# A change to a kernel

A Trainium2 kernel in raw Bass. Each change is traced through the code before it is run; then its result is given, and at the end why.

## The inputs

From the reference program:

~~~python
kernel_name = 'mk_decoder_preln_d2_seqx_r8_6e50c3'
~~~

The reference program's inputs, by name, type and shape:

~~~text
x: float32 [2, 256, 512]
ctx_4096: float32 [2, 512, 512]
L0_attn_wq: float32 [512, 512]
L0_attn_wk: float32 [512, 16]
L0_attn_wv: float32 [512, 16]
L0_attn_wo: float32 [512, 512]
L0_xattn_x1_scale: float32 [1]
L0_xattn_x1_zp: float32 [1]
L0_xattn_x2_scale: float32 [1]
L0_xattn_x2_zp: float32 [1]
L0_ffn_W_base: float32 [512, 512]
L0_ffn_b_base: float32 [512]
L0_ffn_W_router: float32 [8, 512]
L0_ffn_A: float32 [8, 16, 512]
L0_ffn_B: float32 [8, 512, 16]
L1_attn_wq: float32 [512, 512]
L1_attn_bq: float32 [512]
L1_attn_wk: float32 [512, 512]
L1_attn_bk: float32 [512]
L1_attn_wv: float32 [512, 512]
L1_attn_bv: float32 [512]
L1_attn_wl: float32 [512, 512]
L1_attn_bl: float32 [512]
L1_xattn_Wq: float32 [1536, 512]
L1_xattn_Wk: float32 [384, 512]
L1_xattn_Wv: float32 [384, 512]
L1_xattn_Wo: float32 [512, 1536]
L1_ffn_W_org: float32 [512, 512]
L1_ffn_lora_down: float32 [8, 512, 64]
L1_ffn_lora_up: float32 [8, 64, 512]
L1_ffn_lora_keys: float32 [8, 128]
L1_ffn_Wq: float32 [128, 512]
~~~

## The kernel

This version passes the check below. Parts that the changes do not touch are left out, as marked.

~~~python
from contextlib import ExitStack
import math
import concourse.bass as bass
from concourse import mybir
F32 = mybir.dt.float32
F32R = mybir.dt.float32r
BF16 = mybir.dt.bfloat16
ALU = mybir.AluOpType
ACT = mybir.ActivationFunctionType
AX = mybir.AxisListType.X
D = 512
B = 2
T = 256
P = 128
NI = T // P
C = D // P
NH, HD = 32, 16
NG = P // 4
KV, GQ, XD = 4, 4, 96
CTX = 512
SX = CTX + T
E0, R0 = 8, 16
E1, R1 = 8, 64
EPS = 1e-5
BIG = 2.0 ** 100
ROUND = 12582912.0
SX_SCALE = 1.0 / math.sqrt(XD)
ITEMS = [("wq0", 4, 512, 0), ("wkv0", 4, 32, 1), ("ctxn0", 4, 512, None), ("ctxn1", 4, 512, None), ("wo0", 4, 512, 2),
# ... lines 29 to 31 left out
ITEMS += [(f"{n}{kv}", r, c, (2 + 2 * kv + j) % 3) for kv in range(KV) for j, (n, r, c) in enumerate([("wxq", 4, 384), ("wxo", 3, 512)])]
ITEMS += [("wdown", 4, 512, 1), ("worg", 4, 512, 2), ("wup", 4, 512, 0)]
ITEM = {name: k for k, (name, _, _, _) in enumerate(ITEMS)}
SCHEDULE = [("w", "wq0"), ("w", "wkv0"), ("ln", 0, 0), ("qkv0", 0), ("ln", 0, 1), ("qkv0", 1), ("ctxq", 0), ("ctxq", 1),
            ("w", "wo0"), ("smax0", 0), ("mrow0", 0), ("w", "wbase"), ("w", "wexp"),
            ("att0", 0, 1), ("mrow0", 1), ("out0", 0), ("ln", 1, 0), ("att0", 1, None), ("quant", 0), ("out0", 1),
            ("w", "wexpb"), ("ln", 1, 1), ("ln", 2, 0), ("quant", 1), ("ffn0", 0), ("ln", 2, 1), ("ln", 3, 0), ("ffn0", 1),
            ("w", "wq1"), ("w", "wk1"), ("w", "wv1"), ("qkv1", 0), ("ln", 3, 1), ("qkv1", 1), ("load1", 0), ("load1", 1),
            ("w", "wxk"), ("w", "wxv"), ("w", "ctxt0"),
# ... lines 41 to 69 left out
def program(nc, dram, out, counts, schedule):
    found, total, sems = {}, {}, {}
    ctx = ExitStack()
    def semaphore(kind):
        if kind not in sems:
            sems[kind] = ctx.enter_context(nc.semaphore(kind))
        return sems[kind]
    def ev(kind, *key, by=1):
        total[kind] = total.get(kind, 0) + by
        found[(kind, *key)] = total[kind]
        return semaphore(kind), by
    def on(kind, *key):
        return semaphore(kind), counts.get((kind, *key), 1)
    def so_far(kind):
        return semaphore(kind), total[kind]
    place, banks_of = {}, {}
    def bank(pe, ring, key, *drains):
        n = banks_of.get(id(ring), 0)
        banks_of[id(ring)] = n + 1
        tile, readers = ring[n % len(ring)]
        for reader in readers:
            pe.wait_ge(*on(*reader))
        readers[:] = drains
        place[key] = tile
        return tile
    with ctx:
        def sb(name, shape, dt=F32):
            return ctx.enter_context(nc.sbuf_tensor(name, shape, dt))
        X = sb("X", [P, B * NI, D])
        H = sb("H", [P, NI, D])
        HH = sb("HH", [P, B, C, T], F32R)
        HL = sb("HL", [P, B, C, T], F32R)
        STK = sb("STK", [P, 16384], F32R)
        STAGE = [sb(f"stage{n}", [P, 2048]) for n in range(2)]
        WH = [sb(f"WH{n}", [P, 2048], F32R) for n in range(3)]
        WL = [sb(f"WL{n}", [P, 2048], F32R) for n in range(3)]
        PT = [sb(f"PT{n}", [P, 1536]) for n in range(2)]
        VX = sb("VX", [P, 5184])
        SG = sb("SG", [P, 2048], F32R)
        ON = sb("ON", [P, 1024])
        KS0 = sb("KS0", [P, B, T], F32R)
        KL0 = sb("KL0", [HD, B, T], F32R)
        V0 = sb("V0", [P, B, NI, HD + 1])
        MT = sb("MT", [NH, T], F32R)
        MX = sb("MX", [P, B, NI, NH])
        DIAG = sb("DIAG", [P, 2, 512], BF16)
        ident = sb("ident", [P, P])
        negid = sb("negid", [P, P])
        identb = sb("identb", [P, P], BF16)
        onesb = sb("onesb", [P, P], BF16)
        mask_s = sb("mask_s", [P, P], BF16)
        mask_t = sb("mask_t", [P, P], BF16)
        rows_a = sb("rows_a", [4, P])
        rows_b = sb("rows_b", [4, P])
        tri = sb("tri", [P, E0, E0])
# ... lines 125 to 127 left out
        rstd = sb("rstd", [P, NI])
        minushalf = sb("minushalf", [P, NI])
        sc = sb("sc", [P, 16])
        biases = sb("biases", [P, 3, C])
        rden = sb("rden", [P, NH])
# ... lines 133 to 137 left out
        ringA = [(ctx.enter_context(nc.psum_tensor(f"psA{n}", [P, 512], F32)), []) for n in range(5)]
        ringB = [(ctx.enter_context(nc.psum_tensor(f"psB{n}", [P, 512], F32)), []) for n in range(3)]
        def q2n(b):
            return VX[:, b * 1024:(b + 1) * 1024].bitcast(BF16).rearrange("p (c n) -> p c n", c=C)
        def corr(b):
            return VX[:, 2048 + b * 512:2560 + b * 512]
        bias0 = VX[:, 3072:3584]
        def q1t(b):
            return VX[:, 3584 + b * 512:4096 + b * 512].bitcast(BF16).rearrange("p (c t) -> p c t", c=C)
        q1n = VX[:, 4608:5120].bitcast(BF16).rearrange("p (i n) -> p i n", i=NI)
        VP = VX[:, 0:NG * 17].rearrange("p (g d) -> p g d", d=17)
        OTS = VX[:, 1088:1088 + 4096].rearrange("p (h t) -> p h t", t=P)
        def vx(b):
            return VX[:, b * 2328:(b + 1) * 2328].rearrange("p (s k d) -> p s k d", s=6, k=KV)
        def qs0(b):
            return STK[:, b * 8192:(b + 1) * 8192].rearrange("p (h t) -> p h t", h=NH)
        def st1(u, what):
            o = (u % 2) * 8192 + what * 4096
            return STK[:, o:o + 4096].rearrange("p (h t) -> p h t", h=NH)
        def group(u, what, rows, g):
            o = (u % 2) * 8192 + what * 4096 + g
            return STK[rows, o:o + 32 * 127 + 1:32].bitcast(F32)
        def kx(b, half):
            o = b * 6144 + half * 3072
            return STK[:, o:o + 3072].rearrange("p (k s) -> p k s", k=KV)
        def qx(n, half):
            o = 12288 + (n % 2) * 2048 + half * 1024
            return STK[:, o:o + 1024].rearrange("p (h t) -> p h t", h=GQ)
        sg4 = SG[:, :].rearrange("p (s m t) -> p s m t", s=2, m=C)
        sg1 = SG[:, :].rearrange("p (s m t) -> p s m t", s=4, m=C)
        sg3 = SG[:, 0:1536].rearrange("p (s c t) -> p s c t", s=2, c=3)
        sgh = SG[:, 0:512].rearrange("p (s t) -> p s t", s=2)
        expand = ON[0:1, 0:D]
        def item(name):
            _, r, c, slot = ITEMS[ITEM[name]]
            return tuple(w[slot][:, 0:r * c].rearrange("p (r c) -> p r c", r=r) for w in (WH, WL))
        def plain(ap):
            return ap.bitcast(F32)
        last_use = {"wq0": ("p_v0", 1), "wkv0": ("p_v0", 1), "wo0": ("p_y", "out0", 1, 1), "wbase": ("p_y", "ffn0", 1, 1),
# ... lines 177 to 181 left out
            last_use[f"wxo{kv}"] = ("p_y", "out4", kv, 1, 1)
        scratch0 = nc.dram_tensor("scratch0", (B, 2, D, T), F32, kind="Internal").ap()
        scratch1 = nc.dram_tensor("scratch1", (B, 3, D, T), F32, kind="Internal").ap()
        scratch2 = nc.dram_tensor("scratch2", (B * NI, D, P), F32, kind="Internal").ap()
        proj1 = [v.rearrange("p (m t) -> p m t", m=C) for v in (H[:, :, :].rearrange("p i d -> p (i d)"), ON[:, :], PT[1][:, 0:1024])]
        block = ctx.enter_context(nc.Block())
        @block.tensor
        def _(pe):
            def split_mm(o, sh, sl, mh, ml, first, last):
                pe.matmul(o, sh, mh, start=first, stop=False)
                pe.matmul(o, sh, ml, start=False, stop=False)
                return pe.matmul(o, sl, mh, start=False, stop=last)
            def scores0(pe, b, n):
                if n == 0:
                    pe.wait_ge(*on(f"d_q0_{b}"))
                    pe.wait_ge(*on(f"d_k0_{b}"))
                i, g = (0, n) if n < 8 else (1, n - 8)
                per = 4 // (i + 1)
                t = bank(pe, ringA, ("s0", b, n), ("m0", b, n))
                tv = t[:, :].rearrange("p (h k) -> p h k", h=per)
                pe.matmul(tv[:, :, i * P:(i + 1) * P], identb[:, :], mask_s[:, :].unsqueeze(1).broadcast_to([P, per, P]),
                          start=True, stop=False, skip_group_check=True)
                for j in range(per):
                    last = pe.matmul(tv[:, j, :], qs0(b)[0:48, g * per + j, i * P:(i + 1) * P], KS0[0:48, b, 0:(i + 1) * P],
                                     start=False, stop=True, skip_group_check=True)
                last.then_inc(*ev("p_s0", b, n))
            def scores1(pe, u, g4):
                if g4 == 0:
                    pe.wait_ge(*on(f"d_l1_{u % 2}", u))
                t = bank(pe, ringA, ("s1", u, g4), ("m1", u, g4))
                for j in range(4):
                    g = 4 * g4 + j
                    last = pe.matmul(t[:, j * P:(j + 1) * P], group(u, 0, slice(0, 20), g), group(u, 1, slice(0, 20), g), start=True, stop=True)
                last.then_inc(*ev("p_s1", u, g4))
            def turn1(pe, u):
                t = bank(pe, ringA, ("v1", u), ("vp", u))
                for g in range(NG):
                    last = pe.transpose(t[:, g * HD:(g + 1) * HD], group(u, 0, slice(64, 80), g), ident[64:80, 64:80])
                last.then_inc(*ev("p_v1", u))
            def scores4(pe, kv, b, n):
                i, h, j = n // 8, n // 2 % 4, n % 2
                if n == 0:
                    pe.wait_ge(*on("q4_low", kv, b, 1))
                    pe.wait_ge(*on("kx_low", "kvlat", b, KV - 1))
                t = bank(pe, ringA, ("s4", kv, b, n), ("m4", kv, b, n))
                pe.matmul(t[:, 0:384], qx(2 * kv + b, 0)[0:XD, h, i * P:(i + 1) * P], kx(b, 0)[0:XD, kv, j * 384:(j + 1) * 384],
                          start=True, stop=True).then_inc(*ev("p_s4", kv, b, n))
            def values0(pe, b, g):
                pt = PT[g % 2]
                pe.wait_ge(*on("e0", b, g, 2))
                if g % 2 == 0:
                    t = bank(pe, ringB, ("o0", b, g // 2), ("on0", b, g // 2))
                else:
                    t = place[("o0", b, g // 2)]
                tv = t[:, 0:272].rearrange("p (i h d) -> p i h d", i=NI, h=8)
                for j in range(4):
                    hh = (g % 2) * 4 + j
                    early = pt[:, 0:1024].rearrange("p (h q) -> p h q", h=4)
                    late = pt[:, 1024:1536].rearrange("p (h q) -> p h q", h=4)
                    pe.matmul(tv[:, 0, hh, :], early[:, j, 0:P], V0[:, b, 0, :], start=True, stop=True)
                    pe.matmul(tv[:, 1, hh, :], early[:, j, P:T], V0[:, b, 0, :], start=True, stop=False)
                    last = pe.matmul(tv[:, 1, hh, :], late[:, j, :], V0[:, b, 1, :], start=False, stop=True)
                last.then_inc(*ev("p_o0", b, g))
            pe.wait_ge(*on("consts"))
            for step in schedule:
                what, *k = step
                if what == "ln":
# ... lines 249 to 261 left out
                elif what == "qkv0":
                    b, = k
                    pe.wait_ge(*on("h_low", 0, b, NI - 1))
                    wh, wl = (pe.wait_ge(*on("split", "wq0")), item("wq0"))[1]
                    for mp in range(2):
                        t = bank(pe, ringA, ("q0", b, mp), ("q0_low", b, mp))
# ... lines 268 to 280 left out
                    for i in range(NI):
                        for c in range(C):
                            last = split_mm(t[:, i * HD:(i + 1) * HD], HH[:, b, c, i * P:(i + 1) * P], HL[:, b, c, i * P:(i + 1) * P],
                                            wh[:, c, HD:2 * HD], wl[:, c, HD:2 * HD], c == 0, c == C - 1)
                    last.then_inc(*ev("p_v0", b))
                elif what == "smax0":
                    b, = k
# ... lines 288 to 294 left out
                        last = pe.transpose(t[0:NH, i * P:(i + 1) * P], MX[:, b, i, :], ident[:, :])
                    last.then_inc(*ev("p_mr0", b))
                elif what == "att0":
                    b, other = k
                    pe.wait_ge(*on(f"d_m0_{b}"))
                    pe.wait_ge(*on("v0_out", b))
                    for g in range(NH // 4):
                        if other is not None:
                            for n in range(3 * g, 3 * g + 3):
                                scores0(pe, other, n)
                        for j in range(2):
# ... lines 306 to 309 left out
                            pe.matmul(tv, KS0[0:49, b, 0:P], qs0(b)[0:49, g * 4 + j * 2:g * 4 + j * 2 + 2, :],
                                      start=False, stop=True, skip_group_check=True).then_inc(*ev("p_t0", b, g, j))
                        t = bank(pe, ringA, ("t0", b, g, 2), ("e0", b, g, 2))
                        tv = t[:, :].rearrange("p (h q) -> p h q", h=4)
                        pe.matmul(tv, identb[:, :], mask_t[:, :].unsqueeze(1).broadcast_to([P, 4, P]),
                                  start=True, stop=False, skip_group_check=True)
                        pe.matmul(tv, KS0[0:49, b, P:T], qs0(b)[0:49, g * 4:g * 4 + 4, P:T],
                                  start=False, stop=True, skip_group_check=True).then_inc(*ev("p_t0", b, g, 2))
                        if g >= 1:
                            values0(pe, b, g - 1)
                    values0(pe, b, NH // 4 - 1)
                elif what == "out0":
                    b, = k
                    for i in range(NI):
                        pe.wait_ge(*on("on0", b, NH // 8 - 1))
                        t = bank(pe, ringA, ("ot0", b, i), ("ot0_low", b, i))
                        for c in range(C):
                            last = pe.transpose(t[:, c * P:(c + 1) * P], ON[:, i * D + c * P:i * D + (c + 1) * P], ident[:, :])
                        last.then_inc(*ev("p_ot0", b, i))
                    pe.wait_ge(*on("split", "wo0"))
                    wh, wl = item("wo0")
                    for i in range(NI):
                        pe.wait_ge(*on("ot0_low", b, i))
                        t = bank(pe, ringA, ("y", "out0", b, i), ("x", "out0", b, i))
                        for c in range(C):
                            last = split_mm(t[:, :], HH[:, b, c, i * P:(i + 1) * P], HL[:, b, c, i * P:(i + 1) * P],
                                            wh[:, c, :], wl[:, c, :], c == 0, c == C - 1)
                        last.then_inc(*ev("p_y", "out0", b, i))
                elif what == "ctxq":
                    b, = k
# ... lines 340 to 493 left out
                    def values4(h):
                        pt = PT[h % 2][:, :].rearrange("p (s q) -> p s q", q=T)
                        pe.wait_ge(*on("e4", kv, b, h, 2))
                        for i in range(NI):
                            for st in range(6):
                                last = pe.matmul(os[i][:, h * (XD + 1):(h + 1) * (XD + 1)], pt[:, st, i * P:(i + 1) * P], vx(b)[:, st, kv, :],
                                                 start=st == 0, stop=st == 5)
                        last.then_inc(*ev("p_o4", kv, b, h))
# ... lines 502 to 581 left out
        def _(act):
            def turned1(act, u):
                act.wait_ge(*on("p_v1", u))
                if u:
                    act.wait_ge(*on("p_o1", u - 1, 7))
                act.wait_ge(*on("vp_ones"))
                act.activation(VP[:, :, 0:HD], place[("v1", u)][:, :].rearrange("p (g d) -> p g d", d=HD), ACT.Copy).then_inc(*ev("vp", u))
            def outs1(act, u, g4):
                act.wait_ge(*on("p_o1", u, g4))
                if g4 == 0 and u:
                    act.wait_ge(*on("d_o1", u - 1))
                act.activation(OTS[0:17, :, :].rearrange("p h (j g) -> p g h j", j=4)[:, 4 * g4:4 * g4 + 4, :, :],
                               place[("o1", u, g4)][0:17, :].rearrange("p (g h j) -> p g h j", g=4, h=NH), ACT.Copy).then_inc(*ev("ots", u, g4))
            for step in schedule:
# ... lines 596 to 605 left out
                elif what == "ln":
                    s, b = k
                    for i in range(NI):
                        act.wait_ge(*on("p_hT", s, b, i))
                        t = place[("hT", s, b, i)]
                        if s == 1:
                            act.activation(q1t(b)[:, :, i * P:(i + 1) * P], t[:, 0:256].bitcast(BF16).rearrange("p (c t) -> p c t", c=C),
                                           ACT.Copy).then_inc(*ev("q1T", b, i))
                        else:
                            act.activation(HH[:, b, :, i * P:(i + 1) * P], t[:, :].rearrange("p (c t) -> p c t", c=C),
                                           ACT.Copy).then_inc(*ev("h_high", s, b, i))
                elif what == "qkv0":
                    b, = k
                    if b:
                        act.wait_ge(*on("d_w0_0"))
                    for mp in range(2):
                        act.wait_ge(*on("p_q0", b, mp))
                        act.activation(sg4[:, 0, 2 * mp:2 * mp + 2, :], place[("q0", b, mp)][:, :].rearrange("p (m t) -> p m t", m=2),
                                       ACT.Copy).then_inc(*ev("q0_high", b, mp))
                    act.wait_ge(*on("p_k0", b))
                    act.wait_ge(*on("consts_v"))
                    act.activation(KS0[0:HD, b, :], place[("k0", b)][0:HD, 0:T], ACT.Copy).then_inc(*ev("k0_high", b))
                elif what == "mrow0":
                    b, = k
                    act.wait_ge(*on("p_mr0", b))
                    if b:
                        act.wait_ge(*on("d_m0_0"))
                    act.activation(MT[:, :], place[("mr0", b)][0:NH, 0:T], ACT.Copy, scale=-1.0).then_inc(*ev("mrow0", b))
                elif what == "att0":
                    b, other = k
                    for g in range(NH // 4):
                        if g >= 2:
                            act.wait_ge(*on("p_o0", b, g - 2))
                        elif b:
                            act.wait_ge(*on("p_o0", b - 1, 6 + g))
                        for j in range(3):
                            act.wait_ge(*on("p_t0", b, g, j))
                            act.activation(PT[g % 2][:, j * 512:(j + 1) * 512], place[("t0", b, g, j)][:, :], ACT.Exp,
                                           scale=0.25).then_inc(*ev("e0", b, g, j))
                elif what == "out0":
                    b, = k
                    for i in range(NI):
                        act.wait_ge(*on("p_ot0", b, i))
                        act.activation(HH[:, b, :, i * P:(i + 1) * P], place[("ot0", b, i)][:, :].rearrange("p (c t) -> p c t", c=C),
                                       ACT.Copy).then_inc(*ev("ot0_high", b, i))
                elif what == "ffn0":
                    b, = k
                    act.wait_ge(*on("lmm", b))
                    act.activation(rt[:, :, 1, :], rt[:, :, 0, :], ACT.Exp).then_inc(*ev("lexp", b))
                    act.wait_ge(*on("p_hwt", b))
                    act.activation(sgh[:, 0, :], place[("hwt", b)][:, 0:T], ACT.Copy).then_inc(*ev("hwt_high", b))
                elif what == "smax1":
                    turned1(act, k[0])
# ... lines 659 to 734 left out
        def _(dve):
            def link(ins):
                ins.then_inc(*ev("v_step"))
                dve.wait_ge(semaphore("v_step"), total["v_step"])
            def maxima0(dve, b, n):
                i, g = (0, n) if n < 8 else (1, n - 8)
                per = 4 // (i + 1)
                dve.wait_ge(*on("p_s0", b, n))
                dve.tensor_reduce(MX[:, b, i, g * per:(g + 1) * per], place[("s0", b, n)][:, :].rearrange("p (h k) -> p h k", h=per),
                                  AX, ALU.max).then_inc(*ev("m0", b, n))
            def maxima1(dve, u, g4):
                dve.wait_ge(*on("p_s1", u, g4))
                dve.tensor_reduce(mx1[:, (u % 2) * 32 + 4 * g4:(u % 2) * 32 + 4 * g4 + 4], place[("s1", u, g4)][:, :].rearrange("p (g k) -> p g k", g=4),
                                  AX, ALU.max).then_inc(*ev("m1", u, g4))
            def maxima4(dve, kv, b):
                if kv or b:
                    dve.wait_ge(*on("p_mr4", *UNITS4[2 * kv + b - 1]))
                for n in range(16):
                    dve.wait_ge(*on("p_s4", kv, b, n))
                    dve.tensor_reduce(small[:, n:n + 1], place[("s4", kv, b, n)][:, 0:384], AX, ALU.max).then_inc(*ev("m4", kv, b, n))
                dve.wait_ge(*on("m4", kv, b, 15))
                dve.tensor_reduce(small[:, 16:24], small[:, 0:16].rearrange("p (g j) -> p g j", j=2), AX, ALU.max).then_inc(*ev("m4s", kv, b))
            mx1 = MX[:, :, :, :].rearrange("p b i h -> p (b i h)")
            def low(o, t, high, key):
                dve.tensor_tensor(out=o, in0=t, in1=plain(high), op=ALU.subtract).then_inc(*ev(*key))
            dve.memset(V0[:, :, :, HD:HD + 1], 1.0)
            dve.memset(onesb[:, :], 1.0)
            dve.memset(plain(KS0[:, :, :]), 1.0).then_inc(*ev("consts_v"))
            dve.wait_ge(*on("d_sc"))
            link(dve.reciprocal(sc[:, 4:5], sc[:, 0:1]))
# ... lines 765 to 771 left out
            for step in schedule:
                what, *k = step
                if what == "ln":
# ... lines 775 to 780 left out
                    if s or b:
                        dve.wait_ge(*so_far("h"))
                    if s == 3 and b == 1:
                        dve.wait_ge(*on("d_w1_0", 2))
# ... lines 785 to 805 left out
                    else:
# ... lines 807 to 814 left out
                        if s == 5:
                            link(dve.tensor_tensor(out=small[:, 32:36], in0=small[:, 24:28], in1=small[:, 28:32], op=ALU.add))
                            dve.tensor_scalar(small[:, 32:36], small[:, 32:36], 1.0 / T, None, ALU.mult).then_inc(*ev("mean", b))
                elif what == "qkv0":
                    b, = k
# ... lines 820 to 825 left out
                    low(KL0[:, b, :], place[("k0", b)][0:HD, 0:T], KS0[0:HD, b, :], ("k0_low", b))
                    dve.wait_ge(*on("p_v0", b))
                    dve.tensor_copy(V0[:, b, :, 0:HD], place[("v0", b)][:, 0:2 * HD].rearrange("p (i d) -> p i d", i=NI)).then_inc(*ev("v0_out", b))
                elif what == "smax0":
                    b, = k
                    for n in range(24):
                        maxima0(dve, b, n)
                elif what == "att0":
                    b, other = k
                    def maxima(q):
                        if other is not None:
                            for n in range(3 * q, 3 * q + 3):
                                maxima0(dve, other, n)
                    maxima(0)
                    for g in range(NH // 8):
                        maxima(2 * g + 1)
                        if g < NH // 8 - 1:
                            maxima(2 * g + 2)
                        dve.wait_ge(*on("p_o0", b, 2 * g + 1))
                        tv = place[("o0", b, g)][:, 0:272].rearrange("p (i h d) -> p i h d", i=NI, h=8)
                        if b or g:
                            dve.wait_ge(*so_far("on0"))
                        link(dve.reciprocal(rden[:, 0:16].rearrange("p (i h) -> p i h", i=NI), tv[:, :, :, HD]))
                        if b and g == 0:
                            dve.wait_ge(*on("p_ot0", 0, NI - 1))
                        for i in range(NI):
                            ins = dve.tensor_tensor(out=ON[:, i * D + g * P:i * D + (g + 1) * P].rearrange("p (h d) -> p h d", d=HD), in0=tv[:, i, :, 0:HD],
                                                    in1=rden[:, i * 8:(i + 1) * 8].unsqueeze(2).broadcast_to([P, 8, HD]), op=ALU.mult)
                        ins.then_inc(*ev("on0", b, g))
                elif what == "out0":
                    b, = k
                    for i in range(NI):
                        dve.wait_ge(*on("ot0_high", b, i))
                        low(HL[:, b, :, i * P:(i + 1) * P], place[("ot0", b, i)][:, :].rearrange("p (c t) -> p c t", c=C),
                            HH[:, b, :, i * P:(i + 1) * P], ("ot0_low", b, i))
                    for i in range(NI):
                        dve.wait_ge(*on("p_y", "out0", b, i))
                        x = X[:, 2 * b + i, :]
                        dve.tensor_tensor(out=x, in0=place[("y", "out0", b, i)][:, :], in1=x, op=ALU.add).then_inc(*ev("x", "out0", b, i))
                    dve.wait_ge(*on("x", "out0", b, NI - 1))
                elif what == "ctxq":
                    b, = k
# ... lines 868 to 874 left out
                    dve.wait_ge(*on("p_cs", b))
                    dve.tensor_scalar(corr(b), place[("cs", b)][:, :], sc[:, 9:10], sc[:, 10:11], ALU.mult, ALU.add).then_inc(*ev("corr", b))
                elif what == "quant":
                    b, = k
                    for i in range(NI):
                        dve.wait_ge(*on("p_y", "quant", b, i))
                        x = X[:, 2 * b + i, :]
                        dve.tensor_scalar(H[:, i, :], place[("y", "quant", b, i)][:, :], small[:, 2 * b + i:2 * b + i + 1], sc[:, 8:9],
# ... lines 883 to 948 left out
                    def diag(g4):
                        if g4 >= 2:
                            dve.wait_ge(*on("p_t1", u, g4 - 2))
                        elif u:
                            dve.wait_ge(*on("p_t1", u - 1, 6 + g4))
                        m = mx1[:, (u % 2) * 32 + 4 * g4:(u % 2) * 32 + 4 * g4 + 4]
                        dve.tensor_tensor(out=DIAG[:, g4 % 2, :].rearrange("p (g k) -> p g k", g=4), in0=negid[:, :].unsqueeze(1).broadcast_to([P, 4, P]),
                                          in1=m.unsqueeze(2).broadcast_to([P, 4, P]), op=ALU.mult).then_inc(*ev("diag", u, g4))
# ... lines 957 to 1020 left out
                elif what == "ffn1a":
# ... lines 1022 to 1035 left out
                    for m in range(C):
# ... lines 1037 to 1039 left out
                        if m % 2:
                            ins.then_inc(*ev("dn_low", b, m // 2))
                elif what == "ffn1b":
                    b, = k
# ... lines 1044 to 1049 left out
        def _(pool):
            def load(n):
                if n >= len(ITEMS):
                    return
                name, r, c, _ = ITEMS[n]
                if n >= 2:
                    before, _, _, slot = ITEMS[n - 2]
                    pool.wait_ge(*(on("q2", int(before[-1])) if slot is None else on("split", before)))
                pool.dma_start(STAGE[n % 2][:, 0:r * c].rearrange("p (r c) -> p r c", r=r),
                               dram[name].rearrange("(r p) c -> p r c", p=P)).then_inc(*ev(f"d_stage{n % 2}", name, by=16))
            load(0)
            load(1)
            pool.memset(ident[:, :], 0.0)
            pool.memset(negid[:, :], 0.0)
            pool.memset(identb[:, :], 0.0)
            pool.memset(mask_s[:, :], 0.0)
            pool.memset(mask_t[:, :], 0.0)
            pool.memset(rows_a[:, :], 0.0)
            pool.memset(rows_b[:, :], -BIG)
            pool.memset(tri[:, :, :], 1.0)
            pool.memset(minushalf[:, :], -0.5).then_inc(*ev("zeros"))
            pool.wait_ge(*on("zeros"))
            for m, fill in ((ident, 1.0), (negid, -1.0), (identb, 1.0)):
                pool.affine_select(out=m[:, :], in_=m[:, :], compare_op=ALU.not_equal, fill=fill, base=0, pattern=[[-1, P]], channel_multiplier=1)
            pool.affine_select(out=mask_s[:, :], in_=mask_s[:, :], compare_op=ALU.is_ge, fill=-BIG, base=0, pattern=[[-1, P]], channel_multiplier=1)
            pool.affine_select(out=mask_t[:, :], in_=mask_t[:, :], compare_op=ALU.is_ge, fill=-BIG, base=0, pattern=[[1, P]], channel_multiplier=-1)
            for m, fill in ((rows_a, 1.0), (rows_b, 0.0)):
                v = m[:, :].rearrange("p (j g) -> p j g", j=4)
                pool.affine_select(out=v, in_=v, compare_op=ALU.not_equal, fill=fill, base=0, pattern=[[1, 4], [0, 32]], channel_multiplier=-1)
            pool.affine_select(out=tri[:, :, :], in_=tri[:, :, :], compare_op=ALU.is_gt, fill=0.0, base=0,
                               pattern=[[1, E0], [-1, E0]], channel_multiplier=0).then_inc(*ev("consts"))
            loaded = 2
            for step in schedule:
                what, *k = step
                if what == "w":
                    name, = k
                    n = ITEM[name]
                    _, r, c, slot = ITEMS[n]
                    if name == "wq0":
                        pool.wait_ge(*on("consts"))
                    while loaded <= n:
                        load(loaded)
                        loaded += 1
                    before = [m for m in range(n) if ITEMS[m][3] == slot]
                    if before:
                        pool.wait_ge(*on(*last_use[ITEMS[before[-1]][0]]))
                    st = STAGE[n % 2][:, 0:r * c]
                    pool.wait_ge(*on("split_high", name))
                    pool.tensor_tensor(out=WL[slot][:, 0:r * c], in0=st, in1=plain(WH[slot][:, 0:r * c]), op=ALU.subtract).then_inc(*ev("split", name))
                    while loaded <= min(n + 2, len(ITEMS) - 1):
                        load(loaded)
                        loaded += 1
                elif what == "ctxq" and k[0] == 1:
                    pool.wait_ge(*so_far("rstd"))
                    for b in range(B):
                        pool.memset(plain(kx(b, 0)[XD:XD + 1, :, :]), 1.0).then_inc(*ev("kx_ones"))
                        pool.wait_ge(*so_far("kx_ones"))
                elif what == "ln":
                    s, b = k
                    pool.wait_ge(*on("var", s, b))
                    pool.tensor_tensor(out=rstd[:, :], in0=var[:, :], in1=minushalf[:, :], op=ALU.pow).then_inc(*ev("rstd", s, b))
        @block.sync
        def _(sp):
            sp.dma_start(X[:, 0:2, :], dram["x"][0:T, :].rearrange("(i p) d -> p i d", p=P)).then_inc(*ev("d_x0", by=16))
            sp.dma_start(sc[:, 0:4], dram["scales"].partition_broadcast(P)).then_inc(*ev("d_sc", by=16))
            sp.dma_start(X[:, 2:4, :], dram["x"][T:2 * T, :].rearrange("(i p) d -> p i d", p=P)).then_inc(*ev("d_x1", by=16))
            sp.dma_start(biases[:, :, :], dram["biases1"]).then_inc(*ev("d_biases", by=16))
            sp.dma_start(bias0, dram["bias0"].partition_broadcast(P)).then_inc(*ev("d_bias0", by=16))
            sp.dma_start(keys_t[:, :], dram["keys"]).then_inc(*ev("d_mix", by=16))
            sp.dma_start(wqx[:, :, :], dram["wqx"].rearrange("(c p) k -> p c k", p=P)).then_inc(*ev("d_mix", by=16))
            for step in schedule:
                what, *k = step
                if what == "qkv0":
# ... lines 1123 to 1125 left out
                    sp.dma_start(scratch0[b].rearrange("s (m p) t -> p s m t", p=P), plain(SG[:, :]).rearrange("p (s m t) -> p s m t", s=2, m=C)
                                 ).then_inc(*ev(f"d_w0_{b}", by=16))
                    sp.wait_ge(*on("k0_low", b))
                    sp.dma_start(plain(KS0[HD:2 * HD, b, :]), plain(KS0[0:HD, b, :])).then_inc(*ev(f"d_k0_{b}", by=16))
                    sp.dma_start(plain(KS0[2 * HD:3 * HD, b, :]), plain(KL0[:, b, :])).then_inc(*ev(f"d_k0_{b}", by=16))
                    sp.wait_ge(*on(f"d_w0_{b}"))
                    for row, half in enumerate((0, 1, 0)):
                        sp.dma_start(plain(qs0(b)[row * HD:(row + 1) * HD, :, :]), scratch0[b, half].rearrange("(h d) t -> d h t", d=HD)
                                     ).then_inc(*ev(f"d_q0_{b}", by=16))
                elif what == "mrow0":
                    b, = k
                    sp.wait_ge(*on("mrow0", b))
                    sp.dma_start(plain(qs0(b)[48:49, :, :]), plain(MT[:, :])).then_inc(*ev(f"d_m0_{b}", by=16))
                elif what == "qkv1":
                    b, = k
                    for n in range(3):
                        sp.wait_ge(*on("qkv1", b, n, 1))
                        sp.dma_start(scratch1[b, n].rearrange("(m p) t -> p m t", p=P), proj1[n]).then_inc(*ev(f"d_w1_{b}", n, by=16))
                elif what == "load1":
                    u, = k
# ... lines 1146 to 1148 left out
                    if u < 2:
                        sp.wait_ge(*on("p_t0", 1, 7, 2))
                        sp.wait_ge(*on("consts"))
                        sp.dma_start(plain(st1(u, 0)[HD:HD + 4, :, :]), rows_b[:, :].unsqueeze(1).broadcast_to([4, NH, P])).then_inc(*ev(name, u, by=16))
                        sp.dma_start(plain(st1(u, 1)[HD:HD + 4, :, :]), rows_a[:, :].unsqueeze(1).broadcast_to([4, NH, P])).then_inc(*ev(name, u, by=16))
                    else:
                        sp.wait_ge(*on("p_t1", u - 2, 7))
                    for n, to in enumerate((st1(u, 0)[0:HD], st1(u, 1)[0:HD], st1(u, 0)[64:64 + HD])):
                        sp.dma_start(plain(to), scratch1[b, n, :, i * P:(i + 1) * P].rearrange("(h d) t -> d h t", d=HD)).then_inc(*ev(name, u, by=16))
                elif what == "att1":
                    u, other = k
# ... lines 1160 to 1187 left out
def kernel(**inputs):
# ... lines 1189 to 1210 left out
    def build(counts):
        nc = bacc.Bacc("TRN2", target_bir_lowering=False, num_devices=1, dynamic_dma_scratch_size=8192)
        dram = {k: nc.dram_tensor(f"in_{k}", arrays[f"in_{k}"].shape, mybir.dt.from_np(arrays[f"in_{k}"].dtype), kind="ExternalInput").ap() for k in t}
        out = nc.dram_tensor("out_0", (B * T, D), F32, kind="ExternalOutput").ap()
        return nc, program(nc, dram, out, counts, SCHEDULE)
    _, counts = build({})
    nc, _ = build(counts)
# ... lines 1218 to 1220 left out
~~~

## The check

Each version is built for the chip and then run in the instruction-level simulator with its race detector on. The run must end, and the outputs must be finite and agree with the reference within bounds. A version can fail by a data race, a semaphore race, a deadlock, NaN or inf, wrong values, a read of memory that it has not written, or a refusal by the build. The simulator fills memory that was never written with NaN and refuses most reads of bytes that still belong to an earlier tile. The race detector takes semaphore waits and drains, with what follows from them, as order. Queue order serves between TensorE's matmuls and transposes, except in the row-tile case below; on another engine it does not order a compute instruction's write after an earlier compute instruction's read, whatever the distance. It also counts as data races, when nothing orders them, two engines on one PSUM bank and 32-partition quadrant, reads included; two matmuls from different row tiles of one tiling mode into one bank and quadrant; and two Pool instructions in which different Q7 cores both read or both write the same 16 partitions, the cores being counted from each operand's start partition. A wait on an engine's compute instruction covers its earlier compute instructions. Most reads of SBUF or PSUM bytes last written under another tensor's name are refused, padding included.

## Change 1, to the kernel above

~~~diff
--- before.py
+++ after.py
@@ -32,9 +32,10 @@
 ITEMS += [(f"{n}{kv}", r, c, (2 + 2 * kv + j) % 3) for kv in range(KV) for j, (n, r, c) in enumerate([("wxq", 4, 384), ("wxo", 3, 512)])]
 ITEMS += [("wdown", 4, 512, 1), ("worg", 4, 512, 2), ("wup", 4, 512, 0)]
 ITEM = {name: k for k, (name, _, _, _) in enumerate(ITEMS)}
-SCHEDULE = [("w", "wq0"), ("w", "wkv0"), ("ln", 0, 0), ("qkv0", 0), ("ln", 0, 1), ("qkv0", 1), ("ctxq", 0), ("ctxq", 1),
+SCHEDULE = [("ln", 0, 0), ("w", "wq0"), ("w", "wkv0"), ("ln", 0, 1), ("consts",), ("qkv0", 0), ("qkv0", 1), ("ctxq", 0), ("ctxq", 1),
             ("w", "wo0"), ("smax0", 0), ("mrow0", 0), ("w", "wbase"), ("w", "wexp"),
-            ("att0", 0, 1), ("mrow0", 1), ("out0", 0), ("ln", 1, 0), ("att0", 1, None), ("quant", 0), ("out0", 1),
+            ("att0", 0, 1, 0, 8), ("mrow0", 1), ("att0", 1, None, 0, 3), ("out0", 0), ("att0", 1, None, 3, 6), ("ln", 1, 0),
+            ("att0", 1, None, 6, 8), ("quant", 0), ("out0", 1),
             ("w", "wexpb"), ("ln", 1, 1), ("ln", 2, 0), ("quant", 1), ("ffn0", 0), ("ln", 2, 1), ("ln", 3, 0), ("ffn0", 1),
             ("w", "wq1"), ("w", "wk1"), ("w", "wv1"), ("qkv1", 0), ("ln", 3, 1), ("qkv1", 1), ("load1", 0), ("load1", 1),
             ("w", "wxk"), ("w", "wxv"), ("w", "ctxt0"),
@@ -109,7 +110,7 @@
         ON = sb("ON", [P, 1024])
         KS0 = sb("KS0", [P, B, T], F32R)
         KL0 = sb("KL0", [HD, B, T], F32R)
-        V0 = sb("V0", [P, B, NI, HD + 1])
+        V0 = sb("V0", [P, B, NI, 3 * HD])
         MT = sb("MT", [NH, T], F32R)
         MX = sb("MX", [P, B, NI, NH])
         DIAG = sb("DIAG", [P, 2, 512], BF16)
@@ -168,6 +169,8 @@
         sg3 = SG[:, 0:1536].rearrange("p (s c t) -> p s c t", s=2, c=3)
         sgh = SG[:, 0:512].rearrange("p (s t) -> p s t", s=2)
         expand = ON[0:1, 0:D]
+        def ot0(b):
+            return plain(SG[:, b * 1024:(b + 1) * 1024]).rearrange("p (c t) -> p c t", c=C)
         def item(name):
             _, r, c, slot = ITEMS[ITEM[name]]
             return tuple(w[slot][:, 0:r * c].rearrange("p (r c) -> p r c", r=r) for w in (WH, WL))
@@ -182,6 +185,7 @@
             last_use[f"wxo{kv}"] = ("p_y", "out4", kv, 1, 1)
         scratch0 = nc.dram_tensor("scratch0", (B, 2, D, T), F32, kind="Internal").ap()
         scratch1 = nc.dram_tensor("scratch1", (B, 3, D, T), F32, kind="Internal").ap()
+        scratch3 = nc.dram_tensor("scratch3", (B, D, T), F32, kind="Internal").ap()
         scratch2 = nc.dram_tensor("scratch2", (B * NI, D, P), F32, kind="Internal").ap()
         proj1 = [v.rearrange("p (m t) -> p m t", m=C) for v in (H[:, :, :].rearrange("p i d -> p (i d)"), ON[:, :], PT[1][:, 0:1024])]
         block = ctx.enter_context(nc.Block())
@@ -193,6 +197,7 @@
                 return pe.matmul(o, sl, mh, start=False, stop=last)
             def scores0(pe, b, n):
                 if n == 0:
+                    pe.wait_ge(*on("consts"))
                     pe.wait_ge(*on(f"d_q0_{b}"))
                     pe.wait_ge(*on(f"d_k0_{b}"))
                 i, g = (0, n) if n < 8 else (1, n - 8)
@@ -229,20 +234,13 @@
             def values0(pe, b, g):
                 pt = PT[g % 2]
                 pe.wait_ge(*on("e0", b, g, 2))
-                if g % 2 == 0:
-                    t = bank(pe, ringB, ("o0", b, g // 2), ("on0", b, g // 2))
-                else:
-                    t = place[("o0", b, g // 2)]
-                tv = t[:, 0:272].rearrange("p (i h d) -> p i h d", i=NI, h=8)
-                for j in range(4):
-                    hh = (g % 2) * 4 + j
-                    early = pt[:, 0:1024].rearrange("p (h q) -> p h q", h=4)
-                    late = pt[:, 1024:1536].rearrange("p (h q) -> p h q", h=4)
-                    pe.matmul(tv[:, 0, hh, :], early[:, j, 0:P], V0[:, b, 0, :], start=True, stop=True)
-                    pe.matmul(tv[:, 1, hh, :], early[:, j, P:T], V0[:, b, 0, :], start=True, stop=False)
-                    last = pe.matmul(tv[:, 1, hh, :], late[:, j, :], V0[:, b, 1, :], start=False, stop=True)
-                last.then_inc(*ev("p_o0", b, g))
-            pe.wait_ge(*on("consts"))
+                for j in range(2):
+                    t = bank(pe, ringB, ("o0", b, g, j), ("on0", b, g, j))
+                    tv = t[0:3 * HD, :].rearrange("p (h q) -> p h q", h=2)
+                    late = pt[:, 1024 + j * T:1024 + (j + 1) * T].rearrange("p (h q) -> p h q", h=2)
+                    pe.matmul(t[0:3 * HD, :], V0[:, b, 0, :], pt[:, j * 512:(j + 1) * 512], start=True, stop=False, skip_group_check=True)
+                    pe.matmul(tv[:, :, P:T], V0[:, b, 1, :], late, start=False, stop=True, skip_group_check=True).then_inc(*ev("p_o0", b, g, j))
+            pe.wait_ge(*on("ident"))
             for step in schedule:
                 what, *k = step
                 if what == "ln":
@@ -295,10 +293,10 @@
                         last = pe.transpose(t[0:NH, i * P:(i + 1) * P], MX[:, b, i, :], ident[:, :])
                     last.then_inc(*ev("p_mr0", b))
                 elif what == "att0":
-                    b, other = k
+                    b, other, g0, g1 = k
                     pe.wait_ge(*on(f"d_m0_{b}"))
                     pe.wait_ge(*on("v0_out", b))
-                    for g in range(NH // 4):
+                    for g in range(g0, g1):
                         if other is not None:
                             for n in range(3 * g, 3 * g + 3):
                                 scores0(pe, other, n)
@@ -317,15 +315,10 @@
                                   start=False, stop=True, skip_group_check=True).then_inc(*ev("p_t0", b, g, 2))
                         if g >= 1:
                             values0(pe, b, g - 1)
-                    values0(pe, b, NH // 4 - 1)
+                    if g1 == NH // 4:
+                        values0(pe, b, g1 - 1)
                 elif what == "out0":
                     b, = k
-                    for i in range(NI):
-                        pe.wait_ge(*on("on0", b, NH // 8 - 1))
-                        t = bank(pe, ringA, ("ot0", b, i), ("ot0_low", b, i))
-                        for c in range(C):
-                            last = pe.transpose(t[:, c * P:(c + 1) * P], ON[:, i * D + c * P:i * D + (c + 1) * P], ident[:, :])
-                        last.then_inc(*ev("p_ot0", b, i))
                     pe.wait_ge(*on("split", "wo0"))
                     wh, wl = item("wo0")
                     for i in range(NI):
@@ -632,22 +625,22 @@
                         act.wait_ge(*on("d_m0_0"))
                     act.activation(MT[:, :], place[("mr0", b)][0:NH, 0:T], ACT.Copy, scale=-1.0).then_inc(*ev("mrow0", b))
                 elif what == "att0":
-                    b, other = k
-                    for g in range(NH // 4):
+                    b, other, g0, g1 = k
+                    for g in range(g0, g1):
                         if g >= 2:
-                            act.wait_ge(*on("p_o0", b, g - 2))
+                            act.wait_ge(*on("p_o0", b, g - 2, 1))
                         elif b:
-                            act.wait_ge(*on("p_o0", b - 1, 6 + g))
+                            act.wait_ge(*on("p_o0", b - 1, 6 + g, 1))
                         for j in range(3):
                             act.wait_ge(*on("p_t0", b, g, j))
                             act.activation(PT[g % 2][:, j * 512:(j + 1) * 512], place[("t0", b, g, j)][:, :], ACT.Exp,
                                            scale=0.25).then_inc(*ev("e0", b, g, j))
                 elif what == "out0":
                     b, = k
-                    for i in range(NI):
-                        act.wait_ge(*on("p_ot0", b, i))
-                        act.activation(HH[:, b, :, i * P:(i + 1) * P], place[("ot0", b, i)][:, :].rearrange("p (c t) -> p c t", c=C),
-                                       ACT.Copy).then_inc(*ev("ot0_high", b, i))
+                    act.wait_ge(*on("d_ot0", b))
+                    act.wait_ge(*on("p_v0", b))
+                    for i in range(NI):
+                        act.activation(HH[:, b, :, i * P:(i + 1) * P], ot0(b)[:, :, i * P:(i + 1) * P], ACT.Copy).then_inc(*ev("ot0_high", b, i))
                 elif what == "ffn0":
                     b, = k
                     act.wait_ge(*on("lmm", b))
@@ -757,7 +750,8 @@
             mx1 = MX[:, :, :, :].rearrange("p b i h -> p (b i h)")
             def low(o, t, high, key):
                 dve.tensor_tensor(out=o, in0=t, in1=plain(high), op=ALU.subtract).then_inc(*ev(*key))
-            dve.memset(V0[:, :, :, HD:HD + 1], 1.0)
+            dve.memset(V0[:, :, :, HD:2 * HD], 0.0)
+            dve.memset(V0[:, :, :, 2 * HD:3 * HD], 1.0)
             dve.memset(onesb[:, :], 1.0)
             dve.memset(plain(KS0[:, :, :]), 1.0).then_inc(*ev("consts_v"))
             dve.wait_ge(*on("d_sc"))
@@ -831,33 +825,31 @@
                     for n in range(24):
                         maxima0(dve, b, n)
                 elif what == "att0":
-                    b, other = k
-                    def maxima(q):
+                    b, other, g0, g1 = k
+                    def normed(g):
+                        for j in range(2):
+                            dve.wait_ge(*on("p_o0", b, g, j))
+                            t = place[("o0", b, g, j)]
+                            rsum = ON[0:HD, j * 512:(j + 1) * 512]
+                            if b or g:
+                                before = (b, g - 1, j) if g else (b - 1, NH // 4 - 1, j)
+                                dve.wait_ge(*on("on0", *before))
+                                dve.wait_ge(*on(f"d_on{j}", *before))
+                            link(dve.reciprocal(rsum, t[2 * HD:3 * HD, :]))
+                            dve.tensor_tensor(out=ON[2 * HD:3 * HD, j * 512:(j + 1) * 512], in0=t[0:HD, :], in1=rsum, op=ALU.mult).then_inc(*ev("on0", b, g, j))
+                    for g in range(g0, g1):
                         if other is not None:
-                            for n in range(3 * q, 3 * q + 3):
+                            for n in range(3 * g, 3 * g + 3):
                                 maxima0(dve, other, n)
-                    maxima(0)
-                    for g in range(NH // 8):
-                        maxima(2 * g + 1)
-                        if g < NH // 8 - 1:
-                            maxima(2 * g + 2)
-                        dve.wait_ge(*on("p_o0", b, 2 * g + 1))
-                        tv = place[("o0", b, g)][:, 0:272].rearrange("p (i h d) -> p i h d", i=NI, h=8)
-                        if b or g:
-                            dve.wait_ge(*so_far("on0"))
-                        link(dve.reciprocal(rden[:, 0:16].rearrange("p (i h) -> p i h", i=NI), tv[:, :, :, HD]))
-                        if b and g == 0:
-                            dve.wait_ge(*on("p_ot0", 0, NI - 1))
-                        for i in range(NI):
-                            ins = dve.tensor_tensor(out=ON[:, i * D + g * P:i * D + (g + 1) * P].rearrange("p (h d) -> p h d", d=HD), in0=tv[:, i, :, 0:HD],
-                                                    in1=rden[:, i * 8:(i + 1) * 8].unsqueeze(2).broadcast_to([P, 8, HD]), op=ALU.mult)
-                        ins.then_inc(*ev("on0", b, g))
+                        if g >= 1:
+                            normed(g - 1)
+                    if g1 == NH // 4:
+                        normed(g1 - 1)
                 elif what == "out0":
                     b, = k
                     for i in range(NI):
                         dve.wait_ge(*on("ot0_high", b, i))
-                        low(HL[:, b, :, i * P:(i + 1) * P], place[("ot0", b, i)][:, :].rearrange("p (c t) -> p c t", c=C),
-                            HH[:, b, :, i * P:(i + 1) * P], ("ot0_low", b, i))
+                        low(HL[:, b, :, i * P:(i + 1) * P], ot0(b)[:, :, i * P:(i + 1) * P], HH[:, b, :, i * P:(i + 1) * P], ("ot0_low", b, i))
                     for i in range(NI):
                         dve.wait_ge(*on("p_y", "out0", b, i))
                         x = X[:, 2 * b + i, :]
@@ -1059,34 +1051,37 @@
                                dram[name].rearrange("(r p) c -> p r c", p=P)).then_inc(*ev(f"d_stage{n % 2}", name, by=16))
             load(0)
             load(1)
-            pool.memset(ident[:, :], 0.0)
-            pool.memset(negid[:, :], 0.0)
-            pool.memset(identb[:, :], 0.0)
-            pool.memset(mask_s[:, :], 0.0)
-            pool.memset(mask_t[:, :], 0.0)
-            pool.memset(rows_a[:, :], 0.0)
-            pool.memset(rows_b[:, :], -BIG)
-            pool.memset(tri[:, :, :], 1.0)
-            pool.memset(minushalf[:, :], -0.5).then_inc(*ev("zeros"))
+            pool.memset(ident[:, :], 0.0).then_inc(*ev("zeros"))
             pool.wait_ge(*on("zeros"))
-            for m, fill in ((ident, 1.0), (negid, -1.0), (identb, 1.0)):
-                pool.affine_select(out=m[:, :], in_=m[:, :], compare_op=ALU.not_equal, fill=fill, base=0, pattern=[[-1, P]], channel_multiplier=1)
-            pool.affine_select(out=mask_s[:, :], in_=mask_s[:, :], compare_op=ALU.is_ge, fill=-BIG, base=0, pattern=[[-1, P]], channel_multiplier=1)
-            pool.affine_select(out=mask_t[:, :], in_=mask_t[:, :], compare_op=ALU.is_ge, fill=-BIG, base=0, pattern=[[1, P]], channel_multiplier=-1)
-            for m, fill in ((rows_a, 1.0), (rows_b, 0.0)):
-                v = m[:, :].rearrange("p (j g) -> p j g", j=4)
-                pool.affine_select(out=v, in_=v, compare_op=ALU.not_equal, fill=fill, base=0, pattern=[[1, 4], [0, 32]], channel_multiplier=-1)
-            pool.affine_select(out=tri[:, :, :], in_=tri[:, :, :], compare_op=ALU.is_gt, fill=0.0, base=0,
-                               pattern=[[1, E0], [-1, E0]], channel_multiplier=0).then_inc(*ev("consts"))
+            pool.affine_select(out=ident[:, :], in_=ident[:, :], compare_op=ALU.not_equal, fill=1.0, base=0, pattern=[[-1, P]],
+                               channel_multiplier=1).then_inc(*ev("ident"))
+            pool.memset(minushalf[:, :], -0.5).then_inc(*ev("minushalf"))
+            pool.wait_ge(*on("minushalf"))
             loaded = 2
             for step in schedule:
                 what, *k = step
-                if what == "w":
+                if what == "consts":
+                    pool.memset(negid[:, :], 0.0)
+                    pool.memset(identb[:, :], 0.0)
+                    pool.memset(mask_s[:, :], 0.0)
+                    pool.memset(mask_t[:, :], 0.0)
+                    pool.memset(rows_a[:, :], 0.0)
+                    pool.memset(rows_b[:, :], -BIG)
+                    pool.memset(tri[:, :, :], 1.0).then_inc(*ev("flat"))
+                    pool.wait_ge(*on("flat"))
+                    for m, fill in ((negid, -1.0), (identb, 1.0)):
+                        pool.affine_select(out=m[:, :], in_=m[:, :], compare_op=ALU.not_equal, fill=fill, base=0, pattern=[[-1, P]], channel_multiplier=1)
+                    pool.affine_select(out=mask_s[:, :], in_=mask_s[:, :], compare_op=ALU.is_ge, fill=-BIG, base=0, pattern=[[-1, P]], channel_multiplier=1)
+                    pool.affine_select(out=mask_t[:, :], in_=mask_t[:, :], compare_op=ALU.is_ge, fill=-BIG, base=0, pattern=[[1, P]], channel_multiplier=-1)
+                    for m, fill in ((rows_a, 1.0), (rows_b, 0.0)):
+                        v = m[:, :].rearrange("p (j g) -> p j g", j=4)
+                        pool.affine_select(out=v, in_=v, compare_op=ALU.not_equal, fill=fill, base=0, pattern=[[1, 4], [0, 32]], channel_multiplier=-1)
+                    pool.affine_select(out=tri[:, :, :], in_=tri[:, :, :], compare_op=ALU.is_gt, fill=0.0, base=0,
+                                       pattern=[[1, E0], [-1, E0]], channel_multiplier=0).then_inc(*ev("consts"))
+                elif what == "w":
                     name, = k
                     n = ITEM[name]
                     _, r, c, slot = ITEMS[n]
-                    if name == "wq0":
-                        pool.wait_ge(*on("consts"))
                     while loaded <= n:
                         load(loaded)
                         loaded += 1
@@ -1101,6 +1096,7 @@
                         loaded += 1
                 elif what == "ctxq" and k[0] == 1:
                     pool.wait_ge(*so_far("rstd"))
+                    pool.wait_ge(*on("consts"))
                     for b in range(B):
                         pool.memset(plain(kx(b, 0)[XD:XD + 1, :, :]), 1.0).then_inc(*ev("kx_ones"))
                         pool.wait_ge(*so_far("kx_ones"))
@@ -1136,6 +1132,21 @@
                     b, = k
                     sp.wait_ge(*on("mrow0", b))
                     sp.dma_start(plain(qs0(b)[48:49, :, :]), plain(MT[:, :])).then_inc(*ev(f"d_m0_{b}", by=16))
+                elif what == "att0":
+                    b, _, g0, g1 = k
+                    for g in list(range(max(g0 - 1, 0), g1 - 1)) + [g1 - 1] * (g1 == NH // 4):
+                        for j in range(2):
+                            h = 4 * g + 2 * j
+                            sp.wait_ge(*on("on0", b, g, j))
+                            sp.dma_start(scratch3[b, h * HD:(h + 2) * HD, :].rearrange("(h d) t -> d h t", d=HD),
+                                         ON[2 * HD:3 * HD, j * 512:(j + 1) * 512].rearrange("p (h t) -> p h t", h=2)).then_inc(*ev(f"d_on{j}", b, g, j, by=16))
+                elif what == "out0":
+                    b, = k
+                    for j in range(2):
+                        sp.wait_ge(*on(f"d_on{j}", b, NH // 4 - 1, j))
+                    sp.wait_ge(*on("d_w0_1"))
+                    sp.dma_start(ot0(b), scratch3[b].rearrange("(c p) t -> p c t", p=P)).then_inc(*ev("d_ot0", b, by=16))
+                    sp.wait_ge(*on("d_ot0", b))
                 elif what == "qkv1":
                     b, = k
                     for n in range(3):
~~~

### Trace

1. Hunks in order, without judgement.
   - `SCHEDULE`: both `ln 0` steps come before `qkv0`; a `("consts",)` step is added; `att0 1` is cut into g 0-3, 3-6 and 6-8, with `out0 0` and `ln 1 0` between the pieces.
   - `V0` grows from 17 to 48 columns. `ot0(b)` is a 1024-column half of `SG`. `scratch3` is added in DRAM.
   - PE: a `consts` wait in `scores0`, `ident` at the top, `values0` rewritten for two ringB banks per g, and the `ON` transposes removed.
   - ACT: three-part `p_o0` keys, and `out0` reads `ot0`.
   - DVE: memsets of `V0`, `normed` through `ON`, and `low` from `ot0`.
   - Pool: constants split in two, `minushalf` awaited, a `consts` wait in `ctxq`.
   - SP: `att0` stores on `d_on0`/`d_on1`, and an `out0` load on `d_ot0`.

2. Startup. Pool does the `ident` memset, waits `zeros`, does the select with `ev("ident")`, then the `minushalf` memset and its wait. `ln 0 0` on Pool waits `var` and needs only `minushalf`, so it does not need `consts`. PE waits `ident` before the first transposes. Could Pool block before `("consts",)`? It passes `ln 0 0` (DVE's `var`), then `w wq0`, which needs `split_high`. ACT reaches that after `ln 0 0`, whose transposes need `rstd`, already issued by Pool. `ln 0 1` goes the same way. No printed line before it waits `consts`. DVE lines 765 to 771 and PE's `ctxq` are left out, so a constant touched there cannot be seen.

3. Readers of the late constants. `identb` and `mask_s` are read in `scores0`, whose n == 0 trip waits `consts`; the first call is in `smax0`, before any `mask_t` read in `att0`. `negid` in `diag` is read by DVE far later, after DVE waited on `p_s0`, and PE posted that only after `consts`. SP waits `consts` in `load1`. These reads are ordered.

4. Pool cores. The `kx` memset starts at partition 96 with one row, so its core is counted as 0, whereas full tiles put partitions 96-111 on core 6. `so_far("rstd")` now ends at `ln 0 1`, ahead of the `consts` writes. Does anything leave them unordered? The added `pool.wait_ge(*on("consts"))` covers them and the earlier `w` subtractions. Inside the step, `flat` is awaited before the selects, and the 4-row tiles start at 0 in both memset and select.

5. `values0`, g=0, j=0. Stationary `V0[:, b, 0, :]` is 128x48 and moving `pt[:, 0:512]` is 128x512: the output is 48 partitions x 512 fp32, one bank. Columns are (h, q), as ACT wrote from `("t0", b, g, 0)`. With `start=True` the bits of quadrants 0 and 1 are cleared and then set. The second matmul has the same M, goes to `tv[:, :, P:T]`, and adds. `late` for j=1 is columns 1280:1536, heads 2 and 3 of the third tile, which matches. Rows 0-15 hold the sums, rows 16-31 zero, rows 32-47 the denominator 16 times.
   `V0` columns 16:32 and 32:48 are memset before `consts_v`; 0:16 come from `tensor_copy`; PE waits `v0_out`, which covers the memsets. All 48 are written under `V0`.

6. `normed`. The reciprocal reads PSUM 32:48 and writes `ON[0:16]`; `link` waits for its completion. The multiply has one PSUM input at 0, one SBUF input at 0, and output at 32. Only one tensor input is in PSUM, as the Trainium skill's "PSUM — Partial Sum Buffer" page requires, and there are not two SBUF inputs to differ in quadrant. Both outputs are SBUF.
   Reuse: for b=0, g=1, j=0 DVE waits `on0(0,0,0)` (last reader of `rsum`) and `d_on0(0,0,0)` (last reader of `ON[32:48]`). For b=1, g=0 `before` is (0,7,j). Both hazards are closed.

7. Do two stores share `d_on0` in flight? The g=1 store waits `on0(b,1,0)`, posted after DVE waited the full `d_on0(b,0,0)`. One is in flight at a time, which meets the DMA page's warning about a shared semaphore. SP ranges: (0,8) gives 0..6 and 7; (0,3) gives 0,1; (3,6) gives 2,3,4; (6,8) gives 5,6,7. Every g occurs once, in the step in which DVE makes it.

8. Ring and cycle check. ringB has 3 tiles. In an uninterrupted run, `values0(g-1)` j=0 needs `on0(g-3,1)` and j=1 needs `on0(g-2,0)`. DVE makes both by iteration g-1, before the maxima of iteration g. PE iteration g needs banks freed by maxima(g) and `e0(g-1)`; maxima(g) follows `normed(g-2)`, whose matmuls PE issued in iteration g-1. ACT's exps for g wait `p_o0(b, g-2, 1)`, also issued in g-1. Steps placed between pieces record their own drains. No cycle is found.

9. The split of `att0 1`. After g=2, PT[0] is still unread. `values0(2)` runs at g=3, and PT[0] is rewritten at g=4 after `p_o0(1,2,1)`. Does `out0 0` or `ln 1 0` touch PT? The printed parts use HH, HL, SG, q1t and X; the `ln` body on DVE is partly left out. SP's `out0 0` follows only stores (1,0) and (1,1), which DVE makes in the first piece; PE then waits `ot0_low`, DVE `ot0_high`, ACT `d_ot0`. All of these are reachable.

10. `out0` data. The store puts row d, head h, time t at `scratch3[b, 16h+d, t]`; the load gives partition p, chunk c the feature 128c+p. That is the layout the removed transposes gave HH. SP waits both final `d_on` counts before the load, so a DRAM read does not rest on queue order.
    The SG load waits `d_w0_1`. That store followed the b=1 writes, and ACT writes b=1 only after `d_w0_0`. `ot0(0)` is columns 0:1024 and `ot0(1)` is 1024:2048, both last written as `SG`.

11. HH and HL. ACT overwrites `HH[:, b]` after `p_v0(b)`, PE's last printed qkv0 reader, itself after `h_low`, which closes DVE's read of HH. DVE writes HL after `ot0_high`, hence after the same point. `sgh` in `ffn0` is written after `p_hwt`, downstream of the `x` results, so the reads of `ot0` are over.

12. Removed signals: `p_ot0` has no printed waiter left, and printed `p_o0` waits carry j. A missing key would fall back to 1 in `counts.get`, which is a danger only in left-out lines. `V0` grows by 496 bytes; the SBUF total cannot be formed from what is printed. The `("consts",)` tuple leaves `k` empty, and `k[0]` sits behind `what == "ctxq" and`.

13. Weighing. No printed access is left unordered, no layout disagrees, and each new operand is legal. The riskiest new access is DVE's rewrite of `ON[32:48]` under a store still reading it, closed by `dve.wait_ge(*on(f"d_on{j}", *before))`. The remaining risk is in unseen lines: an old key, an early constant, or space. The forecast is a pass.

Verdict before the run: it passes the check (chance of passing: 80 in 100).

### Result

The version passed the check.

## Why change 1 passed

A near version failed with a data race:

~~~text
RaceCondition: Serialization hazard (Pool instruction with Q7 core 6 writing SBUF partitions 96-111 then Pool instruction with Q7 core 0 writing SBUF partitions 96-111): the earlier instruction is Pool instruction #30 and engine Pool is only synchronized with Pool instructions through #23 when the current instruction issues; two Q7 cores both reading, or both writing, the same 16 SBUF partitions at the same time can corrupt data and hang the Pool engine (seen on trn2 hardware). Make the Pool engine wait for the earlier instruction's completion before it issues the current one.
Earlier instruction:
[cut]
~~~

From that version to this one:

~~~diff
--- before.py
+++ after.py
@@ -1097,4 +1097,5 @@
                 elif what == "ctxq" and k[0] == 1:
                     pool.wait_ge(*so_far("rstd"))
+                    pool.wait_ge(*on("consts"))
                     for b in range(B):
                         pool.memset(plain(kx(b, 0)[XD:XD + 1, :, :]), 1.0).then_inc(*ev("kx_ones"))
~~~

The weak place is the Pool queue around `("consts",)`. The change moves the selects on `negid`, `identb`, `mask_s`, `mask_t` and `tri` behind the `ln 0` steps. The `so_far("rstd")` wait in `ctxq` therefore names an increment issued before them. Next, `pool.memset(plain(kx(b, 0)[XD:XD + 1, :, :]), 1.0)` writes one row at partition 96. Its core is counted from the operand's start, so core 0 writes partitions 96-111. The full-height constant tiles have core 6 writing those same partitions.

The added `pool.wait_ge(*on("consts"))` makes Pool wait for the last select, and a wait on an engine's compute instruction covers its earlier compute instructions. The near version lacks only this line. Its message names core 6, then core 0, on 96-111, with Pool known complete only through #23 while #30 is the earlier instruction. #30 is likely one of the full-height constant instructions, and the later one the first `kx` memset; the cut message does not print the pair.

Before the change, the constants were built ahead of the loop and `wq0` waited `consts`, so the later `rstd` wait covered them. The rule on two cores sharing 16 partitions comes from the check and the message. The Trainium skill's "GPSIMD Engine Reference" adds that consecutive Pool instructions are not a barrier between cores.

The trace in hindsight. The forecast was right. Step 4 decided it: it named core 0 against core 6, saw that `so_far("rstd")` now ends at `ln 0 1`, and closed on the added wait.

Step 13 ranks as riskiest the `ON[32:48]` rewrite; the near version's fault lay in step 4's place instead.

The counts hold on recount: 48 stationary columns, stores 0..6 and 7, pieces 0,1 / 2,3,4 / 5,6,7, and 496 added bytes of `V0` per partition (2 x 2 x 31 x 4).

The pass settles the doubts of steps 2, 9, 12 and 13 about left-out lines: in the simulator an early constant, the unseen `ln` body and an old key, and at the build SBUF space. It settles none of the first three for a chip.

To carry over. When Pool setup work is moved later in a schedule, check each later Pool instruction on an operand that starts at another partition: its existing wait may now name an increment issued before the moved work.
